# A change to a kernel

A Trainium2 kernel in raw Bass. Each change is traced through the code before it is run; then its result is given, and at the end why.

## The inputs

The reference program's inputs, by name, type and shape:

~~~text
L0_attn_hidden_states: float32 [4, 256, 512]
L0_attn_Wq: float32 [4096, 512]
L0_attn_bq: float32 [4096]
L0_attn_Wk: float32 [1024, 512]
L0_attn_bk: float32 [1024]
L0_attn_Wv: float32 [1024, 512]
L0_attn_bv: float32 [1024]
L0_attn_Wo: float32 [512, 4096]
L0_attn_M: float32 [8, 128, 128]
L0_attn_z: float32 [8, 128]
L0_ffn_W_base: float32 [512, 512]
L0_ffn_b_base: float32 [512]
L0_ffn_W_router: float32 [8, 512]
L0_ffn_A: float32 [8, 16, 512]
L0_ffn_B: float32 [8, 512, 16]
L1_attn_in_proj_w: float32 [18560, 512]
L1_attn_conv_w: float32 [10240, 1, 4]
L1_attn_conv_b: float32 [10240]
L1_attn_dt_bias: float32 [128]
L1_attn_A_log: float32 [128]
L1_attn_D: float32 [128]
L1_attn_norm_w: float32 [8192]
L1_attn_out_proj_w: float32 [512, 8192]
L1_ffn_W_up: float32 [512, 512]
L1_ffn_gate_w: float32 [4, 512]
L1_ffn_expert_bias: float32 [4]
L1_ffn_lora_A: float32 [4, 8, 512]
L1_ffn_lora_B: float32 [4, 512, 8]
~~~

## The kernel

This version passes the check below. Parts that the changes do not touch are left out, as marked.

~~~python
import concourse.bass as bass
import numpy as np
from concourse import mybir
from contextlib import ExitStack
F32 = mybir.dt.float32
F32R = mybir.dt.float32r
ALU = mybir.AluOpType
ACT = mybir.ActivationFunctionType
AX = mybir.AxisListType
P = 128
TOKENS, DIM = 1024, 512
NT = TOKENS // P
KT = DIM // P
HALF = 512
SEQS, CHUNKS = 4, 2
# ... lines 16 to 18 left out
SH, SP_, SG = 128, 64, 8
GH = SH // SG
UH = GH // 2
CT = UH * SP_ // P
INTER = SH * SP_
CONV_TILES = 2 + 2 * CT
PROJ_TILES = 2 + 4 * CT
TAPS = 4
PAR = CONV_TILES * (TAPS + 1) + 2 * 2 * CT
# ... lines 28 to 30 left out
UNIT = 2 * NT * UH + SEQS * UH
STEPS = 2 * NT
# ... lines 33 to 40 left out
def mixer_kernel(nc, x_in, wq, bq, wo, mt, z, ffn0, ffn1, w_in, w_dt, par, dt_bias, a_log, w_out, out):
    sems = []
    with ExitStack() as ctx:
# ... lines 44 to 49 left out
        bank = ctx.enter_context(nc.psum_tensor("bank", [P, 8, HALF], F32))
        ident = sb("ident", [P, P])
# ... lines 52 to 55 left out
        xdt = sb("xdt", [P, 2, UH * SP_])
        ssm_norm = Norm(nc, ctx, sems, "pn", x, ident, bank, xn=xdt)
        with ExitStack() as inner:
            n = Norm(nc, inner, sems, "e0n", x, ident, bank)
            w = ExpertWeights(nc, inner, sems, "e0", *ffn0, experts=8, rank=16)
            attention_sems = []
            attention_block(nc, attention_sems, x, xh, xl, ident, bank, x_in, wq, bq, wo, mt, z, w, n)
            experts_block(nc, sems, "e0", x, xh, xl, ident, bank, w, n, experts=8, rank=16, top2=True,
                          scaling=2.0, next_norm=ssm_norm, finished=attention_sems)
        with ExitStack() as inner:
            ssm_block(nc, inner, sems, ssm_norm, x_saved, ident, bank, x, xh, xl, xdt, w_bufs, w_in, w_dt, par, dt_bias,
                      a_log, w_out, ncs_dram, ecs_dram, units_dram, ffn1, out)
class Norm:
    def __init__(self, nc, ctx, sems, tag, x, ident, bank, xn=None):
        self.x, self.ident, self.bank = x, ident, bank
        def sb(name, shape, dt=F32):
            return ctx.enter_context(nc.sbuf_tensor(f"{tag}_{name}", shape, dt))
        def sem(name):
            return taken(nc, sems, (f"{tag}_{name}"))
# ... lines 75 to 87 left out
def rsqrt_vector(nc, dve, link, small, sd_ready, waits=1):
# ... lines 89 to 96 left out
    def link(ins):
        count[0] += 1
        ins.then_inc(n.chain, 1)
        dve.wait_ge(n.chain, count[0])
# ... lines 101 to 106 left out
        last = nc.vector.bn_aggr(n.mv[:, t, :], n.stats[:, t, :])
# ... lines 108 to 110 left out
    link(nc.vector.scalar_tensor_tensor(out=n.small[:, 4, :], in0=n.mv[:, :, 0], scalar=-1.0,
                                        in1=n.small[:, 5, :], op0=ALU.mult, op1=ALU.mult))
# ... lines 113 to 137 left out
def norm_tensor(nc, pe, n, after=None):
    for t in range(NT):
# ... lines 140 to 142 left out
        for k in range(KT):
            last = nc.tensor.transpose(n.bank[:, t % 2, k * P:(k + 1) * P], n.xn[:, t % 2, k * P:(k + 1) * P],
                                       n.ident[:])
# ... lines 146 to 148 left out
def three_pass(nc, out, ah, al, bh, bl, first, last):
    nc.tensor.matmul(out, ah, bh, start=first, stop=False)
    nc.tensor.matmul(out, ah, bl, start=False, stop=False)
    return nc.tensor.matmul(out, al, bh, start=False, stop=last)
def attention_block(nc, sems, x, xh, xl, ident, bank, x_in, wq, bq, wo, mt, z, next_weights, next_norm):
    with ExitStack() as ctx:
        def sb(name, shape, dt=F32):
            return ctx.enter_context(nc.sbuf_tensor("a_" + name, shape, dt))
        def sem(name):
            return taken(nc, sems, ("a_" + name))
        n = Norm(nc, ctx, sems, "a", x, ident, bank)
# ... lines 160 to 200 left out
        with nc.Block() as block:
            @block.sync
            def _(sp):
# ... lines 204 to 207 left out
                with nc.allow_non_contiguous_dma("first query head's bias of each group"):
# ... lines 209 to 220 left out
            def _(pool):
                nc.gpsimd.memset(ident[:], 1.0).then_inc(zeroed, 1)
                pool.wait_ge(zeroed, 1)
                nc.gpsimd.affine_select(out=ident[:], in_=ident[:], compare_op=ALU.is_equal, fill=0.0, base=0,
# ... lines 225 to 284 left out
            def _(dve):
                count = [0]
                def link(ins):
                    count[0] += 1
                    ins.then_inc(chain, 1)
                    dve.wait_ge(chain, count[0])
# ... lines 291 to 304 left out
                for i in range(1, AH + 2):
# ... lines 306 to 313 left out
                    if i <= AH:
# ... lines 315 to 321 left out
                        first = (h % 2) * NT
                        link(nc.vector.tensor_scalar(rden[:, h % 2, :], bank[:, 5, first:first + NT], DEN_EPS, None,
# ... lines 324 to 402 left out
def experts_block(nc, sems, tag, x, xh, xl, ident, bank, w, n, *, experts, rank, top2, scaling, split_low=False,
# ... lines 404 to 406 left out
    with ExitStack() as ctx:
        def sb(name, shape, dt=F32):
            return ctx.enter_context(nc.sbuf_tensor(f"{tag}_{name}", shape, dt))
        def sem(name):
            return taken(nc, sems, (f"{tag}_{name}"))
# ... lines 412 to 433 left out
        with nc.Block() as block:
# ... lines 435 to 471 left out
                def link(ins):
                    count[0] += 1
                    ins.then_inc(chain, 1)
                    dve.wait_ge(chain, count[0])
# ... lines 476 to 532 left out
            def _(pe):
# ... lines 534 to 557 left out
                for hf in range(2):
                    pe.wait_ge(hw_ready, (hf + 1) * NT // 2)
                    for q in range(NT // 2):
                        last = nc.tensor.transpose(bank[0:ER, hf, q * P:(q + 1) * P], hw[:, hf * NT // 2 + q, :],
                                                   ident[:])
# ... lines 563 to 573 left out
        last = three_pass(nc, bank[:, 2 * (j % 2) + hf, :], w_h[:, j % 2, k, :], w_l[:, j % 2, k, :],
                          xh[:, k, cols], xl[:, k, cols], k == 0, k == KT - 1)
    return last
def ssm_block(nc, ctx, sems, n, x_saved, ident, bank, acc, xh, xl, xdt, w_bufs, w_in, w_dt, par, dt_bias, a_log, w_out,
# ... lines 578 to 580 left out
    def sem(name):
        return taken(nc, sems, ("m_" + name))
    CW = UH * P
    XW = UH * SP_
    CONV_PAR = CONV_TILES * (TAPS + 1)
    par_all = sb("par_all", [P, SG, PAR])
    par_conv = sb("par_conv", [P, CONV_PAR])
    par_dn = sb("par_dn", [P, PAR - CONV_PAR])
# ... lines 589 to 592 left out
    mt = sb("mt", [P, ROW_BUFS, UH, P])
# ... lines 594 to 617 left out
    with ExitStack() as earlier:
        xc = earlier.enter_context(nc.sbuf_tensor("m_xc", [P, 2, CT, TOKENS], F32))
        gate = earlier.enter_context(nc.sbuf_tensor("m_gate", [P, 2, CT, TOKENS], F32))
# ... lines 621 to 625 left out
    positive, abs_exp, recip, square = (xc[:, 1, i, :] for i in range(CT))
    series, dt_cm, adt, ncs = (gate[:, 1, i, :] for i in range(CT))
# ... lines 628 to 636 left out
    wa_h, wb_h, b_h = weight_parts(xh[:].rearrange("p k t -> p (k t)"))
    wa_l, wb_l, b_l = weight_parts(xl[:].rearrange("p k t -> p (k t)"))
    hwt_h = z_h[0:ER, :, :, :].rearrange("p a c l -> p a (c l)")
    hwt_l = z_l[0:ER, :, :, :].rearrange("p a c l -> p a (c l)")
    xn = wo_raw
    spare = w_raw[:].rearrange("p a k c -> p (a k c)")
    used = [0]
    def small_part(size):
        used[0] += size
        return spare[:, used[0] - size:used[0]]
    hl = small_part(NT * (ER + E_N)).rearrange("p (t c) -> p t c", t=NT)
    hw = small_part(NT * ER).rearrange("p (t c) -> p t c", t=NT)
    sel = small_part(3 * NT * E_N).rearrange("p (i t e) -> p i t e", i=3, t=NT)
    best = small_part(2 * NT).rearrange("p (i t) -> p i t", i=2)
    rank_of = small_part(E_N)
    bias_sb = small_part(E_N)
    csmall = small_part(6 * NT).rearrange("p (i t) -> p i t", i=6)
    dt_loaded = sem("dt_loaded")
    bias_loaded = sem("bias_loaded")
    dt_hi = sem("dt_hi")
    dt_split = sem("dt_split")
    dt_mm = sem("dt_mm")
    ones_ready = sem("ones_ready")
    a_ready = sem("a_ready")
    abs_ready = sem("abs_ready")
    e_ready = sem("e_ready")
    positive_ready = sem("positive_ready")
    chain = sem("chain")
    dt_ready = sem("dt_ready")
    ncs_ready = sem("ncs_ready")
# ... lines 667 to 672 stand in the diff
    ecs_stored = sem("ecs_stored")
    units_stored = sem("units_stored")
    acc_zeroed = sem("acc_zeroed")
    sq_zeroed = sem("sq_zeroed")
    par_loaded = sem("par_loaded")
    pool_built = sem("pool_built")
    conv_par_ready = sem("conv_par_ready")
    dn_par_ready = sem("dn_par_ready")
    w_loaded = [sem(f"w_loaded{i}") for i in range(W_BUFS)]
    w_hi = sem("w_hi")
    w_split = sem("w_split")
    wo_loaded = [sem(f"wo_loaded{i}") for i in range(WO_BUFS)]
    wo_hi = sem("wo_hi")
    wo_split = sem("wo_split")
    rows_loaded = [sem(f"rows_loaded{i}") for i in range(ROW_BUFS)]
    e_loaded = [sem(f"e_loaded{i}") for i in range(2)]
    unit_loaded = [sem(f"unit_loaded{i}") for i in range(2)]
    load_begun = sem("load_begun")
    proj_done = sem("proj_done")
    first_tap = sem("first_tap")
    conv_done = sem("conv_done")
    silu_done = sem("silu_done")
    gate_done = sem("gate_done")
    clamped = sem("clamped")
    decay_ready = sem("decay_ready")
    mt_ready = sem("mt_ready")
    cb_first_done = sem("cb_first_done")
    cb_last_done = sem("cb_last_done")
    cb_ready = sem("cb_ready")
    cb_across_done = sem("cb_across_done")
# ... lines 703 to 771 left out
    def own(kind):
        return kind != "lead"
    def ahead(kind, s):
        return kind != "last" if s >= STEPS else kind != "lead"
    def behind(kind, s):
        return kind != "lead" and (s >= 0 or kind != "first")
    def has_tile(kind, m):
        return kind != "last" if m >= LEAD else kind != "lead"
# ... lines 780 to 790 left out
    def spread(values):
        return values.unsqueeze(2).to_broadcast([P, UH, SP_])
# ... lines 793 to 796 left out
    def run(step, prepare):
        for s in range(NT, STEPS):
            prepare(s)
            step(-1, s, "lead")
        for g in range(SG):
            kind = "first" if g == 0 else "last" if g == SG - 1 else "middle"
            for s in range(STEPS):
                step(g, s, kind)
    with nc.Block() as block:
        @block.sync
        def _(sp):
# ... lines 808 to 836 left out
            def load_unit(g, half):
                sp.dma_start(unit[:, half, :], unit_parts[g, half]).then_inc(unit_loaded[half], 16)
# ... lines 839 to 859 left out
            sp.dma_start(par_all[:], par).then_inc(par_loaded, 16)
# ... lines 861 to 866 left out
            def prepare(s):
                if s == 12:
                    sp.wait_ge(ncs_ready, 1)
                    sp.dma_start(ncs_dram.rearrange("t h s -> h t s"),
                                 ncs.rearrange("p (t s) -> p t s", t=NT)).then_inc(ncs_stored, 16)
                if s == 13:
                    sp.wait_ge(ncs_stored, 16)
                    for row in range(ROW_BUFS):
                        load_rows(0, row)
                if s == 14:
                    sp.wait_ge(exps_ready, 1)
                    sp.dma_start(ecs_dram, ecs[:].rearrange("p a b -> p (a b)")).then_inc(ecs_stored, 16)
                    sp.wait_ge(packed_ready, 3)
                    sp.dma_start(units_dram.rearrange("u p c -> p u c"), packed).then_inc(units_stored, 16)
                    sp.wait_ge(ecs_stored, 16)
                    load_e(0, 1)
                    load_e(0, 3)
                    sp.wait_ge(units_stored, 16)
            def step(g, s, kind):
# ... lines 886 to 894 left out
                if own(kind) and ahead(kind, s + ROW_BUFS):
# ... lines 896 to 898 left out
                    if has_tile(kind, m) and has_tile(kind, m + 5):
                        sp.wait_ge(w_split, tile_at(g, m + 2))
                        sp.sem_inc(load_begun, 1)
                        load_tile(g, m + 5)
                if s % 2 == 1 and own(kind) and ahead(kind, s + 4):
                    sp.wait_ge(y_ready, at(g, s))
                    load_e(g, s + 4)
                if own(kind) and t == 3 and (half == 0 or kind != "last"):
                    sp.wait_ge(xdt_ready, at(g, NT * half))
                    load_unit(g + half, 1 - half)
            run(step, prepare)
            for t in range(NT):
                sp.wait_ge(added, t + 1)
                sp.dma_start(out[t], acc[:, t, :]).then_inc(stored, 16)
            sp.wait_ge(stored, 16 * NT)
        @block.gpsimd
        def _(pool):
            nc.gpsimd.memset(ones[:], 1.0)
            nc.gpsimd.memset(causal[:], 1.0).then_inc(pool_built, 1)
            pool.wait_ge(pool_built, 1)
            nc.gpsimd.affine_select(out=causal[:], in_=causal[:], compare_op=ALU.is_ge, fill=0.0, base=0,
                                    pattern=[[1, P]], channel_multiplier=-1).then_inc(pool_built, 1)
            nc.gpsimd.memset(ones_row, 1.0).then_inc(ones_ready, 1)
            nc.gpsimd.memset(sq_acc[:], 0.0).then_inc(sq_zeroed, 1)
            pool.wait_ge(sq_zeroed, 1)
            pool.wait_ge(dt_hi, 1)
            nc.gpsimd.tensor_tensor(dt_l, dt_raw.rearrange("p (k h) -> p k h", k=KT), f(dt_h),
                                    ALU.subtract).then_inc(dt_split, 1)
            def prepare(s):
                if s == NT:
                    w_low(-1, LEAD)
# ... lines 930 to 935 stand in the diff
                nc.gpsimd.tensor_tensor(w_l[:, m % 2, :, :], w_raw[:, m % W_BUFS, :, :],
                                        f(w_h[:, m % 2, :, :]), ALU.subtract).then_inc(w_split, 1)
            def to_chunk_end(g, s):
                g, s = g + s // STEPS, s % STEPS
                half, t = divmod(s, NT)
                pool.wait_ge(xdt_ready, at(g, s))
                pool.wait_ge(unit_loaded[half], (g + 1) * 16)
                pool.wait_ge(off_done, pair(g, s - 2))
                first = 2 * NT * UH + t // CHUNKS * UH
                nc.gpsimd.tensor_tensor(xdd[:].rearrange("p (h c) -> p h c", h=UH),
                                        xdt[:, s % 2, :].rearrange("p (h c) -> p h c", h=UH),
                                        spread(unit[:, half, first:first + UH]), ALU.mult).then_inc(xdd_ready, 1)
            def step(g, s, kind):
                t = s % NT
                for m in EARLY[s] + LATE[s]:
                    if has_tile(kind, m) and has_tile(kind, m + 2):
                        w_low(g, m + 2)
                if own(kind):
                    pool.wait_ge(zh_ready, at(g, s))
                    nc.gpsimd.tensor_tensor(z_l[:, s % 2, :, :], zg[:], f(z_h[:, s % 2, :, :]),
                                            ALU.subtract).then_inc(zl_ready, 1)
                    pool.wait_ge(sq_ready, at(g, s))
                    nc.gpsimd.tensor_tensor(ysq[:, 0:2, :], ysq[:, 0:2, :], ysq[:, 2:4, :],
                                            ALU.add).then_inc(sq_pair, 1)
                    pool.wait_ge(sq_pair, g * STEPS + (s + 1))
                    nc.gpsimd.tensor_tensor(sq_acc[:, t, :], sq_acc[:, t, :], ysq[:, 0, :],
                                            ALU.add).then_inc(sq_first, 1)
                    pool.wait_ge(sq_first, g * STEPS + (s + 1))
                    nc.gpsimd.tensor_tensor(sq_acc[:, t, :], sq_acc[:, t, :], ysq[:, 1, :],
                                            ALU.add).then_inc(sq_summed, 1)
                if s % 2 == 1 and ahead(kind, s + 1):
# ... lines 967 to 990 left out
            run(step, prepare)
# ... lines 992 to 997 left out
        def _(act):
# ... lines 999 to 1001 left out
            def evict(g, m):
# ... lines 1003 to 1006 left out
                if is_conv[n]:
                    act.wait_ge(conv_par_ready, g + (2 if n >= LEAD else 1))
                    act.wait_ge(z_ready if ORDER[n] < 2 else y_ready, at(g, free))
                    w = conv_par(m)
                    nc.scalar.activation(dst, src, ACT.Identity, bias=par_conv[:, w + TAPS:w + TAPS + 1],
                                         scale=par_conv[:, w + TAPS - 1:w + TAPS]).then_inc(first_tap, 1)
# ... lines 1013 to 1022 left out
            def decay(g, s):
                g, s = g + s // STEPS, s % STEPS
                half, t = divmod(s, NT)
                act.wait_ge(rows_loaded[s % ROW_BUFS], (g * (STEPS // ROW_BUFS) + (s // ROW_BUFS + 1)) * 16)
                act.wait_ge(unit_loaded[half], (g + 1) * 16)
                for h in range(UH):
                    own_row = unit[:, half, NT * UH + t * UH + h:NT * UH + t * UH + h + 1]
                    last = nc.scalar.activation(mt[:, s % ROW_BUFS, h, :], mt[:, s % ROW_BUFS, h, :], ACT.Relu,
                                                bias=own_row)
                last.then_inc(clamped, 1)
                act.wait_ge(clamped, at(g, s))
                slot = mt[:, s % ROW_BUFS, :, :]
                nc.scalar.activation(slot, slot, ACT.Exp, scale=-1.0).then_inc(decay_ready, 1)
# ... lines 1036 to 1042 left out
            def weights_high(t):
                if t == 1:
                    act.wait_ge(dt_loaded, 16)
                    nc.scalar.activation(dt_h, dt_raw.rearrange("p (k h) -> p k h", k=KT), ACT.Copy).then_inc(dt_hi, 1)
                if t in (3, 5):
                    w_high(-1, LEAD + t // 4)
            norm_scalar(nc, act, n, xh, after=weights_high)
            def prepare(s):
                if s == NT:
                    act.wait_ge(bias_loaded, 32)
                    nc.scalar.activation(a_pos[:], alog[:], ACT.Exp).then_inc(a_ready, 1)
                    act.wait_ge(dt_mm, 1)
                    pre = bank[:, 4:6, :].rearrange("p a c -> p (a c)")
                    nc.scalar.activation(abs_exp, pre, ACT.Abs, bias=bias[:, 0:1]).then_inc(abs_ready, 1)
                    act.wait_ge(abs_ready, 1)
                    nc.scalar.activation(abs_exp, abs_exp, ACT.Exp, scale=-1.0).then_inc(e_ready, 1)
                    nc.scalar.activation(positive, pre, ACT.Relu, bias=bias[:, 0:1]).then_inc(positive_ready, 1)
                if s == 13:
                    act.wait_ge(ncs_ready, 1)
                    v = ncs.rearrange("p (b c s) -> p b c s", b=SEQS, c=CHUNKS)
                    nc.scalar.activation(ecs[:], v[:, :, 1, :], ACT.Exp, scale=-1.0)
                    for b in range(SEQS):
                        last = nc.scalar.activation(end[:, b, :], v[:, b, 0, :], ACT.Exp, bias=neg_last[:, b:b + 1])
                    last.then_inc(exps_ready, 1)
            def step(g, s, kind):
                half, t = divmod(s, NT)
                for m in EARLY[s]:
                    if has_tile(kind, m):
                        evict(g, m)
                        if has_tile(kind, m + 2):
                            w_high(g, m + 2)
# ... lines 1074 to 1080 stand in the diff
                if s == STEPS - 1 and kind != "last":
                    act.wait_ge(cb_across_done, g + 2)
# ... lines 1083 to 1088 stand in the diff
                for m in LATE[s]:
                    if has_tile(kind, m):
                        evict(g, m)
                        w_high(g, m + 2)
                if own(kind):
                    act.wait_ge(y_ready, at(g, s))
                    act.wait_ge(sq_summed, at(g, s - 1))
                    nc.scalar.activation(ysq[:], y[:], ACT.Square).then_inc(sq_ready, 1)
                    act.wait_ge(z_ready, at(g, s))
                    act.wait_ge(out_done, at(g, s - 2))
                    nc.scalar.activation(z_h[:, s % 2, :, :], zg[:], ACT.Copy).then_inc(zh_ready, 1)
                for m in LATE[s]:
                    if has_tile(kind, m):
                        silu(g, m)
                if kind == "last" and s == NT + 1:
                    act.wait_ge(ew_loaded, 80)
                    act.wait_ge(ew_padded, 1)
                    act.wait_ge(proj_done, tile_at(LAST, LEAD - 1))
                    nc.scalar.activation(wa_h, wa_raw, ACT.Copy).then_inc(ew_hi, 1)
                if kind == "last" and s in (NT + 2, NT + 3):
                    ks = slice(2 * (s % 2), 2 * (s % 2) + 2)
                    nc.scalar.activation(wb_h[:, ks, :], wb_raw[:, ks, :], ACT.Copy).then_inc(ew_hi, 1)
                if kind == "last" and s == NT + 4:
                    nc.scalar.activation(b_h, b_raw, ACT.Copy).then_inc(ew_hi, 1)
                if kind == "last" and s == STEPS - 2:
                    act.wait_ge(crs_ready, 1)
                    for t in range(HT):
                        nc.scalar.activation(acc[:, t, :], acc[:, t, :], ACT.Identity,
                                             scale=csmall[:, 5, t:t + 1]).then_inc(scaled, 1)
            def root_of_sums(hf):
                act.wait_ge(cvar_ready, hf + 1)
# ... lines 1120 to 1135 left out
                nc.scalar.activation(hwt_h[:, hf, :], bank[0:ER, hf, :], ACT.Copy).then_inc(hwt_hi, 1)
            run(step, prepare)
            root_of_variance(0)
            high(0)
            root_of_sums(1)
            high(1)
            read_a(0)
            high(2)
            read_a(1)
            high(3)
            read_a(2)
            read_a(3)
            root_of_variance(1)
            lora_high(0)
            high(4)
            high(5)
            read_a(4)
            high(6)
            read_a(5)
            high(7)
            read_a(6)
            read_a(7)
            lora_high(1)
        @block.vector
        def _(dve):
            count = [0]
            def link(ins):
                count[0] += 1
                ins.then_inc(chain, 1)
                dve.wait_ge(chain, count[0])
            def term(k):
# ... lines 1167 to 1175 stand in the diff
                    link(nc.vector.reciprocal(recip, recip))
# ... lines 1177 to 1185 stand in the diff
                    nc.vector.scalar_tensor_tensor(out=dt_cm, in0=series, scalar=2.0, in1=positive,
                                                   op0=ALU.mult, op1=ALU.add).then_inc(dt_ready, 1)
# ... lines 1188 to 1193 stand in the diff
                        last = nc.vector.tensor_tensor_scan(ncs[:, cols], ones_row, adt[:, cols], 0.0, ALU.mult, ALU.add)
# ... lines 1195 to 1200 stand in the diff
                    dve.wait_ge(dt_turned, 1)
                    nc.vector.tensor_copy(packed[:, :, 0:heads].rearrange("p u (t h) -> p t u h", t=NT),
                                          bank[:, 4:6, :].rearrange("p a (q u h) -> p (a q) u h", u=UNITS, h=UH)
                                          ).then_inc(packed_ready, 1)
                    dve.wait_ge(rest_turned, 1)
# ... lines 1206 to 1217 stand in the diff
                dst = place(m).rearrange("p (b l) -> p b l", b=SEQS)
                length = TOKENS // SEQS
                for back in range(1, TAPS):
                    w = conv_par(m) + TAPS - 1 - back
                    ins = nc.vector.scalar_tensor_tensor(
                        out=dst[:, :, back:], in0=src[:, :, 0:length - back], scalar=par_conv[:, w:w + 1],
                        in1=dst[:, :, back:], op0=ALU.mult, op1=ALU.add)
                    if back < TAPS - 1:
                        ins.then_inc(tap_chain, 1)
                        dve.wait_ge(tap_chain, (conv_at(g, m) - LEAD_CONVS - 1) * (TAPS - 2) + back)
                ins.then_inc(conv_done, 1)
            def add_out(g, s):
                dve.wait_ge(out_done, at(g, s))
                dve.wait_ge(acc_zeroed, 1)
                nc.vector.tensor_tensor(acc[:, s % NT, :], acc[:, s % NT, :], bank[:, 7, :],
                                        ALU.add).then_inc(acc_added, 1)
            def times_dt(g, s):
                g, s = g + s // STEPS, s % STEPS
                half, t = divmod(s, NT)
                dve.wait_ge(unit_loaded[half], (g + 1) * 16)
                dve.wait_ge(x_turned, at(g, s))
                dve.wait_ge(diag_done, at(g, s - 2))
                if s % 2 == 0:
                    dve.wait_ge(xdd_ready, pair(g, s - 2))
                nc.vector.tensor_tensor(xdt[:, s % 2, :].rearrange("p (h c) -> p h c", h=UH),
                                        bank[:, 6, :].rearrange("p (h c) -> p h c", h=UH),
                                        spread(unit[:, half, t * UH:(t + 1) * UH]), ALU.mult).then_inc(xdt_ready, 1)
            def wo_low(g, half, k):
                dve.wait_ge(wo_hi, wo_at(g, half, k))
                nw = 2 * CT + half * CT + k
                nc.vector.scalar_tensor_tensor(out=wo_l[:, k, :], in0=wo_raw[:, k % WO_BUFS, :],
                                               scalar=par_dn[:, nw:nw + 1], in1=f(wo_h[:, k, :]),
                                               op0=ALU.mult, op1=ALU.subtract).then_inc(wo_split, 1)
            def cb_evict(part):
                nc.vector.tensor_tensor(cb[:, part * CT:(part + 1) * CT, :],
                                        bank[:, 5, :].rearrange("p (b c) -> p b c", c=P),
                                        causal[:].unsqueeze(1).to_broadcast([P, CT, P]),
                                        ALU.mult).then_inc(cb_ready, 1)
            def mask(g, s):
                g, s = g + s // STEPS, s % STEPS
                dve.wait_ge(decay_ready, at(g, s))
                dve.wait_ge(cb_ready, g * 2 + (1 if s < CT else 2))
                slot = mt[:, s % ROW_BUFS, :, :]
                nc.vector.tensor_tensor(slot, slot, cb[:, s % NT, :].unsqueeze(1).to_broadcast([P, UH, P]),
                                        ALU.mult).then_inc(mt_ready, 1)
            def step(g, s, kind):
                half, t = divmod(s, NT)
                if behind(kind, s - 2):
# ... lines 1266 to 1275 stand in the diff
                    dve.wait_ge(dn_par_ready, g + 1)
                if s == STEPS - 1 and kind != "last":
                    dve.wait_ge(cb_last_done, g + 2)
                    cb_evict(1)
                if ahead(kind, s + 1) and s != STEPS - 1:
                    times_dt(g, s + 1)
                if own(kind) and t == 1:
                    for k in range(CT):
                        wo_low(g, half, k)
                for m in EARLY[s]:
                    if has_tile(kind, m) and is_conv[m % TILES]:
                        taps(g, m)
                if s == STEPS - 2 and kind != "last":
                    dve.wait_ge(cb_first_done, g + 2)
                    cb_evict(0)
                if own(kind):
                    if s % 2 == 1:
                        dve.wait_ge(off_done, pair(g, s))
                        dve.wait_ge(e_loaded[s // 2 % 2], (g * 4 + (s // 4 + 1)) * 32)
                        off = e[:, s // 2 % 2, :, :]
                        nc.vector.tensor_tensor(off, bank[:, 5, :].rearrange("p (c l) -> p c l", c=CT), off,
                                                ALU.mult).then_inc(off_ready, 1)
                    dve.wait_ge(diag_done, at(g, s))
                    dve.wait_ge(ecs_stored, 16)
                    dve.wait_ge(sq_ready, at(g, s - 1))
                    dve.wait_ge(z_ready, at(g, s - 1))
                    for ct in range(CT):
                        d = half * CT + ct
                        last = nc.vector.scalar_tensor_tensor(
                            out=y[:, ct, :], in0=xc[:, half, ct, t * P:(t + 1) * P], scalar=par_dn[:, d:d + 1],
                            in1=bank[:, 4, ct * P:(ct + 1) * P], op0=ALU.mult, op1=ALU.add)
                    if s % 2 == 1:
                        last.then_inc(dx_added, 1)
                        dve.wait_ge(dx_added, g * (STEPS // 2) + (s // 2 + 1))
                        dve.wait_ge(off_ready, pair(g, s))
                        last = nc.vector.tensor_tensor(y[:], y[:], off, ALU.add)
                    last.then_inc(y_ready, 1)
                    dve.wait_ge(y_ready, at(g, s))
                    dve.wait_ge(zl_ready, at(g, s - 1))
                    if t == 0:
# ... lines 1316 to 1327 stand in the diff
            def variance_of_sums(hf):
                tiles = slice(hf * HT, (hf + 1) * HT)
                dve.wait_ge(ssum_done, hf + 1)
                dve.wait_ge(w_split, tile_at(LAST, LEAD - 1))
                nc.vector.tensor_scalar(csmall[:, 0, tiles], bank[:, 3, tiles], 1.0 / INTER, SSM_EPS,
                                        ALU.mult, ALU.add).then_inc(cvar_ready, 1)
            def sums_to_scale(hf):
                tiles = slice(hf * HT, (hf + 1) * HT)
                rsqrt_vector(nc, dve, link, csmall[:, :, tiles], csd_ready, hf + 1)
                dve.sem_inc(crs_ready, 1)
            def statistics(t):
                dve.wait_ge(combined, t + 1)
                return n.statistics(nc, t)
            def variance(hf, last):
                link(last)
                for t in range(hf * HT, (hf + 1) * HT):
                    last = nc.vector.bn_aggr(n.mv[:, t, :], n.stats[:, t, :])
                link(last)
                tiles = slice(hf * HT, (hf + 1) * HT)
                nc.vector.tensor_scalar(n.small[:, 0, tiles], n.mv[:, tiles, 1], LN_EPS, None,
                                        ALU.add).then_inc(nvar_ready, 1)
            def variance_to_scale(hf):
                tiles = slice(hf * HT, (hf + 1) * HT)
                rsqrt_vector(nc, dve, link, n.small[:, :, tiles], nsd_ready, hf + 1)
                link(nc.vector.scalar_tensor_tensor(out=n.small[:, 4, tiles], in0=n.mv[:, tiles, 0], scalar=-1.0,
                                                    in1=n.small[:, 5, tiles], op0=ALU.mult, op1=ALU.mult))
            def normalise(t):
                if t >= HT:
                    dve.wait_ge(xn_turned, t - HT + 1)
                nc.vector.tensor_scalar(xn[:, t % HT, :], acc[:, t, :], n.small[:, 5, t:t + 1], n.small[:, 4, t:t + 1],
                                        ALU.mult, ALU.add).then_inc(xn_ready, 1)
# ... lines 1359 to 1396 left out
            run(step, prepare)
# ... lines 1398 to 1432 left out
        def _(pe):
# ... lines 1434 to 1444 left out
            def turn(g, s):
# ... lines 1446 to 1450 left out
                for ct in range(CT):
                    last = nc.tensor.transpose(bank[:, 6, ct * P:(ct + 1) * P], xc[:, half, ct, t * P:(t + 1) * P],
                                               ident[:])
                last.then_inc(x_turned, 1)
            def diag(g, s):
# ... lines 1456 to 1458 left out
                for h in range(UH):
# ... lines 1460 to 1472 left out
            def add_up(g, s):
                pe.wait_ge(zl_ready, at(g, s))
                pe.wait_ge(acc_added, at(g, s - 1))
                half, t = divmod(s, NT)
                if t == 0:
                    pe.wait_ge(wo_split, wo_at(g, half, CT - 1))
                for ct in range(CT):
                    last = three_pass(nc, bank[:, 7, :], z_h[:, s % 2, ct, :], z_l[:, s % 2, ct, :],
                                      wo_h[:, ct, :], wo_l[:, ct, :], ct == 0, ct == CT - 1)
                last.then_inc(out_done, 1)
            def dt_half(hf):
                cols = slice(hf * HALF, (hf + 1) * HALF)
                for k in range(KT):
                    last = three_pass(nc, bank[:, 4 + hf, :], dt_h[:, k, :], dt_l[:, k, :], xh[:, k, cols], xl[:, k, cols],
                                      k == 0, k == KT - 1)
                return last
            def first_half_of_dt(t):
                if t == 5:
                    pe.wait_ge(dt_split, 1)
                    pe.wait_ge(n.lo_ready, NT // 2)
                    dt_half(0)
            norm_tensor(nc, pe, n, first_half_of_dt)
            def prepare(s):
                if s == NT:
                    pe.wait_ge(n.lo_ready, NT)
                    dt_half(1).then_inc(dt_mm, 1)
                if s == 13:
                    pe.wait_ge(dt_ready, 1)
                    pe.wait_ge(positive_ready, 1)
                    for t in range(NT):
# ... lines 1503 to 1517 stand in the diff
                    cols = slice((part * CT + i) * P, (part * CT + i + 1) * P)
                    last = nc.tensor.matmul(bank[:, 5, i * P:(i + 1) * P], b_cm[:, cols], c_cm[:, cols],
                                            start=True, stop=True)
                return last
            def step(g, s, kind):
                if ahead(kind, s + 1) and s != STEPS - 1:
                    turn(g, s + 1)
                if own(kind):
                    diag(g, s)
                if s == STEPS - 2 and kind != "last":
                    pe.wait_ge(silu_done, conv_at(g, C_TILE))
                    pe.wait_ge(off_ready, pair(g, s - 1))
                    within(0).then_inc(cb_first_done, 1)
                if own(kind) and s % 2 == 1 and s != STEPS - 1:
                    across(g, s)
                todo = [m for m in PROJECTED[s] if has_tile(kind, m)]
                if s == STEPS - 1:
                    for m in todo:
                        project(g, m, 0)
                    if kind != "last":
                        pe.wait_ge(cb_ready, g * 2 + 4)
                    if own(kind):
                        across(g, s)
                    for m in todo:
                        project(g, m, 1)
                    if kind != "last":
                        pe.wait_ge(cb_across_ready, g + 2)
                        turn(g, s + 1)
                else:
                    for m in todo[:1]:
# ... lines 1548 to 1557 left out
                if s == STEPS - 2 and kind != "last":
# ... lines 1559 to 1561 left out
                    for b in range(SEQS):
                        first = b * CHUNKS * P
                        last = nc.tensor.matmul(bank[:, 6, b * P:(b + 1) * P], b_cm[:, first:first + P],
                                                c_cm[:, first + P:first + 2 * P], start=True, stop=True)
# ... lines 1566 to 1573 left out
            def turn_norm(t):
# ... lines 1575 to 1579 left out
                for k in range(KT):
                    last = nc.tensor.transpose(bank[:, turn_bank(t), k * P:(k + 1) * P],
                                               xn[:, t % HT, k * P:(k + 1) * P], ident[:])
# ... lines 1583 to 1603 left out
            def turn_lora(hf):
                pe.wait_ge(hw_ready, (hf + 1) * HT)
                pe.wait_ge(xn_lo, HT - 1 if hf == 0 else NT - 1)
                for q in range(HT):
                    last = nc.tensor.transpose(bank[0:ER, hf, q * P:(q + 1) * P], hw[:, hf * HT + q, :], ident[:])
# ... lines 1609 to 1615 left out
            run(step, prepare)
# ... lines 1617 to 1692 left out
~~~

## The check

Each version is built for the chip and then run in the instruction-level simulator with its race detector on. The run must end, and the outputs must be finite and agree with the reference within bounds. A version can fail by a data race, a semaphore race, a deadlock, NaN or inf, wrong values, a read of memory that it has not written, or a refusal by the build. The simulator fills memory that was never written with NaN and refuses most reads of bytes that still belong to an earlier tile.

## Change 1, to the kernel above

~~~diff
--- before.py
+++ after.py
@@ -667,6 +667,7 @@
     exps_ready = sem("exps_ready")
     dt_turned = sem("dt_turned")
     rest_turned = sem("rest_turned")
+    end_turned = sem("end_turned")
     packed_ready = sem("packed_ready")
     x_stored = sem("x_stored")
     ncs_stored = sem("ncs_stored")
@@ -930,6 +931,7 @@
                     w_low(-1, LEAD + 1)
                 if s == STEPS - 1:
                     pool.wait_ge(units_stored, 16)
+                    pool.wait_ge(unit_loaded[0], 16)
                     nc.gpsimd.memset(acc[:], 0.0).then_inc(acc_zeroed, 1)
             def w_low(g, m):
                 pool.wait_ge(w_hi, tile_at(g, m))
@@ -1074,7 +1076,7 @@
                 if own(kind) and t == 1:
                     for k in range(CT):
                         wo_high(g, half, k)
-                if ahead(kind, s + 2):
+                if ahead(kind, s + 2) and not (kind == "lead" and s == STEPS - 1):
                     decay(g, s + 2)
                 if kind == "last" and s == STEPS - 3:
                     root_of_sums(0)
@@ -1083,6 +1085,8 @@
                     act.wait_ge(off_done, pair(g, s))
                     nc.scalar.activation(cb_across[:], bank[:, 6, :].rearrange("p (b s) -> p b s", b=SEQS),
                                          ACT.Copy).then_inc(cb_across_ready, 1)
+                if kind == "lead" and s == STEPS - 1:
+                    decay(g, s + 2)
                 for m in EARLY[s]:
                     if has_tile(kind, m) and is_conv[m % TILES]:
                         silu(g, m)
@@ -1167,9 +1171,14 @@
                 link(nc.vector.scalar_tensor_tensor(out=series, in0=series, scalar=1.0 / (2 * k + 1), in1=square,
                                                     op0=ALU.add, op1=ALU.mult))
             norm_vector(nc, dve, n, xh, xl)
-            def prepare(s):
+            def copy_conv_par(g):
+                nc.vector.tensor_copy(par_conv[:], par_all[:, bass.ds(g, 1), 0:CONV_PAR].rearrange(
+                    "p a b -> p (a b)")).then_inc(conv_par_ready, 1)
+                dve.wait_ge(conv_par_ready, g + 1)
+            def prepare_dt(s):
                 if s == NT:
                     dve.wait_ge(par_loaded, 16)
+                    copy_conv_par(0)
                     dve.wait_ge(pool_built, 2)
                     dve.wait_ge(e_ready, 1)
                     link(nc.vector.tensor_scalar(recip, abs_exp, 2.0, None, ALU.add))
@@ -1177,9 +1186,10 @@
                     link(nc.vector.tensor_tensor(abs_exp, abs_exp, recip, ALU.mult))
                     link(nc.vector.tensor_tensor(square, abs_exp, abs_exp, ALU.mult))
                 if s == 11:
-                    link(nc.vector.tensor_scalar(series, square, 1.0 / 13.0, None, ALU.mult))
-                    for k in range(5, 0, -1):
-                        term(k)
+                    term(4)
+                    term(3)
+                    term(2)
+                    term(1)
                     link(nc.vector.scalar_tensor_tensor(out=series, in0=series, scalar=1.0, in1=abs_exp,
                                                         op0=ALU.add, op1=ALU.mult))
                     dve.wait_ge(positive_ready, 1)
@@ -1188,6 +1198,11 @@
                     dve.wait_ge(dt_ready, 1)
                     dve.wait_ge(a_ready, 1)
                     link(nc.vector.tensor_scalar(adt, dt_cm, a_pos[:, 0:1], None, ALU.mult))
+            def prepare_late(s):
+                if s == 10:
+                    link(nc.vector.tensor_scalar(series, square, 1.0 / 13.0, None, ALU.mult))
+                    term(5)
+                if s == 12:
                     dve.wait_ge(ones_ready, 1)
                     for t in range(NT):
                         cols = slice(t * P, (t + 1) * P)
@@ -1195,6 +1210,7 @@
                     link(last)
                     v = ncs.rearrange("p (b c s) -> p b c s", b=SEQS, c=CHUNKS)
                     nc.vector.tensor_scalar(neg_last[:], v[:, :, 0, P - 1], -1.0, None, ALU.mult).then_inc(ncs_ready, 1)
+            def prepare_turned(s):
                 if s == 13:
                     heads = NT * UH
                     dve.wait_ge(x_stored, 16)
@@ -1206,12 +1222,18 @@
                     nc.vector.tensor_scalar(packed[:, :, heads:2 * heads].rearrange("p u (t h) -> p t u h", t=NT),
                                             bank[:, 6:8, :].rearrange("p a (q u h) -> p (a q) u h", u=UNITS, h=UH),
                                             -1.0, None, ALU.mult).then_inc(packed_ready, 1)
+                if s == 14:
+                    heads = NT * UH
+                    dve.wait_ge(end_turned, 1)
                     nc.vector.tensor_copy(packed[:, :, 2 * heads:].rearrange("p u (b h) -> p b u h", b=SEQS),
                                           bank[:, 4, :].rearrange("p (b u h) -> p b u h", u=UNITS, h=UH)
                                           ).then_inc(packed_ready, 1)
                     dve.wait_ge(packed_ready, 3)
                     nc.vector.tensor_copy(unit[:, 0, :], packed[:, 0, :]).then_inc(unit_loaded[0], 16)
                     dve.wait_ge(unit_loaded[0], 16)
+            def prepare(s):
+                prepare_dt(s)
+                prepare_turned(s)
             def taps(g, m):
                 dve.wait_ge(first_tap, conv_at(g, m))
                 src = both(m).rearrange("p a (b l) -> p (a b) l", b=2)
@@ -1266,10 +1288,8 @@
                     add_out(g, s - 2)
                 if kind == "last" and s == STEPS - 3:
                     variance_of_sums(0)
-                if s == NT and kind != "last":
-                    nc.vector.tensor_copy(par_conv[:], par_all[:, bass.ds(g + 1, 1), 0:CONV_PAR].rearrange(
-                        "p a b -> p (a b)")).then_inc(conv_par_ready, 1)
-                    dve.wait_ge(conv_par_ready, g + 2)
+                if s == NT and kind in ("first", "middle"):
+                    copy_conv_par(g + 1)
                 if s == 0 and own(kind):
                     nc.vector.tensor_copy(par_dn[:], par_all[:, bass.ds(g, 1), CONV_PAR:PAR].rearrange(
                         "p a b -> p (a b)")).then_inc(dn_par_ready, 1)
@@ -1316,12 +1336,16 @@
                         dve.wait_ge(gate_done, gate_at(g, half * LEAD - 1))
                     nc.vector.tensor_tensor(zg[:], y[:], gate[:, half, :, t * P:(t + 1) * P],
                                             ALU.mult).then_inc(z_ready, 1)
+                if kind == "lead" and s == STEPS - 1:
+                    times_dt(g, s + 1)
                 if ahead(kind, s + 2):
                     mask(g, s + 2)
                 if kind == "last" and s == STEPS - 3:
                     sums_to_scale(0)
-                if s == STEPS - 1 and kind != "last":
+                if s == STEPS - 1 and kind in ("first", "middle"):
                     times_dt(g, s + 1)
+                if kind == "lead":
+                    prepare_late(s)
                 for m in LATE[s]:
                     if has_tile(kind, m):
                         taps(g, m)
@@ -1503,15 +1527,18 @@
                         last = nc.tensor.transpose(bank[:, 4 + t // 4, (t % 4) * P:(t % 4 + 1) * P],
                                                    dt_cm[:, t * P:(t + 1) * P], ident[:])
                     last.then_inc(dt_turned, 1)
+                    pe.wait_ge(ncs_ready, 1)
+                    for t in range(NT):
+                        last = nc.tensor.transpose(bank[:, 6 + t // 4, (t % 4) * P:(t % 4 + 1) * P],
+                                                   ncs[:, t * P:(t + 1) * P], ident[:])
+                    last.then_inc(rest_turned, 1)
+                if s == 14:
                     pe.wait_ge(exps_ready, 1)
-                    for t in range(NT):
-                        nc.tensor.transpose(bank[:, 6 + t // 4, (t % 4) * P:(t % 4 + 1) * P], ncs[:, t * P:(t + 1) * P],
-                                            ident[:])
-                    pe.wait_ge(packed_ready, 1)
+                    pe.wait_ge(packed_ready, 2)
                     for b in range(SEQS):
                         last = nc.tensor.transpose(bank[:, 4, b * P:(b + 1) * P], end[:, b, :], ident[:])
-                    last.then_inc(rest_turned, 1)
-                if s == 14:
+                    last.then_inc(end_turned, 1)
+                if s == 15:
                     pe.wait_ge(packed_ready, 3)
             def within(part):
                 for i in range(CT):
~~~

### Trace

1. Hunks in order.
 - `end_turned`: new semaphore.
 - Pool, s=15: extra wait `unit_loaded[0]` >= 16 before `memset(acc)`.
 - Scalar: the lead `decay(-1, 17)` moves from before the `cb_across` copy to after it.
 - Vector: `copy_conv_par(g)` is factored out, and group 0's call moves into prepare at s=8.
 - Vector: the series start and `term(5)` move to `prepare_late(10)`; terms 4 to 1 stay at s=11.
 - Vector: the scan and `neg_last` move to `prepare_late(12)`.
 - Vector: the third packed part and the `unit[:, 0, :]` copy move from s=13 to s=14, behind `end_turned`.
 - Vector, lead s=15: `times_dt` moves before `mask`.
 - PE: `ncs` transposes (banks 6, 7) wait on `ncs_ready` and signal `rest_turned`; `end` transposes (bank 4) move to s=14 behind `packed_ready` 2; the wait for 3 moves to s=15.

2. `par_conv`. At s=8 Vector waits `par_loaded` 16 and copies slice `bass.ds(0, 1)`; `conv_par_ready` becomes 1. The lead evict waits for -1+2 = 1. First group: `copy_conv_par(1)` at s=8 gives 2, and its wait is g'+1 = 2, the old g+2. Group 6 calls `copy_conv_par(7)` and reaches 8. "last" does not call it, as before. Counts agree at both ends.

3. Series. `term(5)` follows the linked `series` write at s=10, then 4, 3, 2, 1 at s=11. The old loop `range(5, 0, -1)` gave the same order. `square` is linked at s=8. Each step goes through `link`, so every same-engine read has a semaphore wait. `dt_cm` still waits `positive_ready`. Values are unchanged.

4. Scan. By the old line numbers, everything through `neg_last` stood under `if s == 11`. Now `adt` is linked at s=11, and at late s=12 come `ones_ready`, the eight scans, `link(last)` and `neg_last`, which increments `ncs_ready`. Readers are SP prepare(12), Scalar prepare(13) and PE prepare(13), all waiting for 1. Contents are ordered.

5. Does SP, now stopped in prepare(12) until late Vector step 12, starve that step? Vector first runs the EARLY[12] taps, needing evictions and projections. SP issues tile m+5 while at tile m, so a tile in EARLY[12] was issued around tile m-5. The Scalar `w_high(m+2)` needs the load issued at m-3. drop The late taps come after `prepare_late`. PE's prepare(13) follows its step 12 projections, and Scalar's wait at 13 follows its step 12. No printed cycle appears.

6. PE s=13. `dt_cm` goes to banks 4 and 5 after `dt_ready` and `positive_ready`, giving `dt_turned`. Then `ncs_ready` precedes eight transposes to banks 6 and 7, giving `rest_turned`. The removed `exps_ready` wait covered `end`, which is read only at s=14 behind that same wait. `exps_ready` itself required `ncs_ready`, so nothing about `ncs` is lost.

7. Packed copies. Vector s=13 reads banks 4:6 (`packed_ready` 1), then 6:8 (2). PE s=14 waits `exps_ready` and 2 before writing bank 4, so the first copy is finished. `end_turned` then releases the third copy (3). Each wait has a producer earlier in its own queue: PE 13, Vector 13, PE 14, Vector 14.

8. Is a bank exposed while `packed_ready` 3 is unmet during PE step 14? `within(0)` writes bank 5, whose last Vector read ended by value 1. The across matmuls write bank 6, read last by the copy that gives 2. Projections use banks 0 to 3 by `2 * (j % 2) + hf`-style indexing where printed. Bank 4 is read by the third copy, and its next printed writer is the diagonal product of group 0, after the s=15 wait for 3. The Trainium skill page on PSUM says collisions are per bank and quadrant, so bank 4 beside 5 or 6 is clean.

9. Lifetime of `end`, now read at PE step 14. Its allocation is in left-out lines. SP's `load_e` comes after `packed_ready` 3, hence after `end_turned`; `cb_evict(0)` follows Vector's wait for `end_turned`; Pool's `acc` memset follows too. Row loads at SP 13 could already overlap the Scalar write of `end`, an ordering the change does not introduce.

10. Unit and `acc`. Vector copies `packed[:, 0, :]` into `unit[:, 0, :]` and adds 16 at s=14. Scalar `decay(-1, 16)` is in step 14 and needs it; Vector reaches the copy in prepare(14), before its `mask` wait. Pool's memset could overwrite `packed` if it lies in `acc`. `units_stored` shows only the DMA's read finished; the new wait for 16 covers Vector's read as well.

11. Can another increment meet Pool's new wait? The next increment of `unit_loaded[0]` is `load_unit(1, 0)` at group 0, s=11, behind `xdt_ready` of (0, 8). Vector makes that after `add_out(0, 0)`, which waits `acc_zeroed`, which follows Pool's wait. The semaphore question is answered by that chain.

12. Lead s=15. Vector does `cb_evict(1)`, `times_dt(-1, 16)`, then `mask(-1, 17)`. `times_dt` needs `x_turned`; PE turns after `cb_ready` -2+4 = 2 (already made by Vector) and `cb_across_ready` 1. Scalar makes that after `cb_across_done`, now without first waiting on rows in `decay`. Nothing PE does in lead waits for `mt_ready`, so postponing `mask` blocks nobody. Late taps already followed `times_dt`. Scalar's `clamped` and `decay_ready` order remains (0,0), (0,1), since EARLY silu and step 0 come later. `xdt` is written after `x_turned`, and the `mt` slot is masked after `decay_ready` of (0, 1) and `cb_ready` -2+2... resolved for (0,1): g becomes 0, s=1, so the wait is 1, already met.

13. Operands: the moved instructions keep their engines and memories; Pool gains no PSUM operand. One extra semaphore counts against the 256 on the core that the skill overview gives, of which some are reserved; the total in use cannot be formed.

14. The riskiest new access is the `end` transpose into bank 4, closed by `pe.wait_ge(packed_ready, 2)` before it and `end_turned` after it. The residual risk is in unseen tile schedules and aliases. No printed fault was found; the forecast is a pass.

Verdict before the run: it passes the check (chance of passing: 84 in 100).

### Result

The version passed the check.

## Why change 1 passed

A near version failed with a data race:

~~~text
RaceCondition: Single-core race (core 0)
WRITE(x) without proper synchronization with prior op READ(x) which is DVE instruction #297, but this WRITE is only synchronized with DVE instructions through #296.
Prior Instruction I-8286 : DVE TensorCopy out=[dt.float32@m_unit_set:[[320, 128], [1, 160]]] in=[dt.float32@x_set:[[4096, 128], [1, 160]]]  update:S[m_unit_loaded0]+=16
Current Instruction I-2914 :  PL Memset wait:S[m_units_stored]>=16 out=[dt.float32@x_set:[[4096, 128], [1, 4096]]] mode=Const constant=0  update:S[m_acc_zeroed]++1
~~~

From that version to this one:

~~~diff
--- before.py
+++ after.py
@@ -932,4 +932,5 @@
                 if s == STEPS - 1:
                     pool.wait_ge(units_stored, 16)
+                    pool.wait_ge(unit_loaded[0], 16)
                     nc.gpsimd.memset(acc[:], 0.0).then_inc(acc_zeroed, 1)
             def w_low(g, m):
~~~

The place most easily broken is Pool's `nc.gpsimd.memset(acc[:], 0.0)`. The message shows that it writes `x_set`, the same bytes from which Vector's `nc.vector.tensor_copy(unit[:, 0, :], packed[:, 0, :])` reads 160 elements per partition: `packed` lies inside what the memset clears.

`pool.wait_ge(units_stored, 16)` does not order that read. The units DMA starts after `packed_ready` 3. Vector waits for the same 3 and then issues its unit copy, so DMA and copy are two independent readers. The near version's message fits: the memset is ordered with Vector only through #296, and the unit copy is #297. Its update, `m_unit_loaded0 += 16`, is exactly what `pool.wait_ge(unit_loaded[0], 16)` waits for, and that line is the only difference.

The rule comes from the code and the message: a writer must be ordered, by a wait, an explicit drain or a chain of them, after the completion of every reader on another engine. The Trainium skill's architecture overview agrees that engines run in parallel and synchronise only through semaphores.

Before the change the copy stood at s=13 and is now at s=14. Likely a chain through later Vector, Scalar and Pool work, partly in left-out lines, ordered it there. Chip behaviour is not run.

The trace in hindsight. The forecast was right. Step 10 decided it: it separates the DMA's read from Vector's read and assigns the second to the new wait. Its condition, `packed` "if it lies in `acc`", is settled by the message. Step 11's semaphore chain recounts correctly: `load_unit(1, 0)` at s=11 needs `xdt_ready` of (0, 8).

Step 14 ranks the `end` transpose as riskiest, although the near run broke at the memset.

Step 5 rests on the left-out `EARLY` table, step 8 on left-out projection and `diag` bodies ("next printed writer" of bank 4 has no printed write), and step 9 on the unseen allocation of `end`. The pass settles those doubts for the simulator only.

To carry over. When a change moves an on-chip copy later and the copy's source shares bytes with a buffer another engine clears, check that the clear waits on that copy's own semaphore, or on something ordered after the copy, not only on a DMA that reads the same source.
